# A change to a kernel

A Trainium2 kernel in raw Bass. Each change is traced through the code before it is run; then its result is given, and at the end why.

## The inputs

The reference program's inputs, by name, type and shape:

~~~text
L0_attn_a_x: float32 [2, 1024, 128]
L0_attn_a_W_qk: float32 [128, 2048]
L0_attn_a_W_out: float32 [1024, 128]
L0_attn_b_W_in: float32 [128, 512]
L0_attn_b_b_in: float32 [512]
L0_attn_b_conv_w: float32 [256, 3]
L0_attn_b_conv_b: float32 [256]
L0_attn_b_W_dt: float32 [256, 64]
L0_attn_b_b_dt: float32 [64]
L0_attn_b_W_B: float32 [256, 64]
L0_attn_b_b_B: float32 [64]
L0_attn_b_W_C: float32 [256, 64]
L0_attn_b_b_C: float32 [64]
L0_attn_b_W_si: float32 [64, 256]
L0_attn_b_b_si: float32 [256]
L0_attn_b_D: float32 [256]
L0_attn_b_W_out: float32 [256, 128]
L0_attn_b_b_out: float32 [128]
L0_ffn_gate_w: float32 [128, 16]
L0_ffn_gate_b: float32 [16]
L0_ffn_shared_wg: float32 [128, 64]
L0_ffn_shared_wu: float32 [128, 64]
L0_ffn_shared_wd: float32 [64, 128]
L0_ffn_experts_wg: float32 [16, 128, 64]
L0_ffn_experts_wu: float32 [16, 128, 64]
L0_ffn_experts_wd: float32 [16, 64, 128]
~~~

## The kernel

This version passes the check below. Parts that the changes do not touch are left out, as marked.

~~~python
from contextlib import ExitStack
import concourse.bass as bass
from concourse import mybir
FP32 = mybir.dt.float32
F32R = mybir.dt.float32r
BF16 = mybir.dt.bfloat16
I32 = mybir.dt.int32
ALU = mybir.AluOpType
ACT = mybir.ActivationFunctionType
AX = mybir.AxisListType
P = 128
BATCH, SEQ, D = 2, 1024, 128
TOKENS = BATCH * SEQ
TILES = TOKENS // P
BANK = 512
GROUPS = TOKENS // BANK
PER = BANK // P
EPS = 1e-5
HEADS, DH = 16, 64
# ... lines 20 to 23 left out
EXPERTS, INTER = 16, 64
STEPS = EXPERTS // 2 + 1
INNER, STATE, TAPS = 256, 64, 3
def wait(eng, sem, value):
    if not isinstance(value, int) or value > 0:
        eng.wait_ge(sem, value)
def bcast(ap, n):
    return ap.unsqueeze(2).to_broadcast([ap.shape[0], ap.shape[1], n])
class Scope:
# ... lines 33 to 39 left out
    def sb(self, name, shape, dt=FP32):
        return self.stack.enter_context(self.nc.sbuf_tensor(f"{self.tag}_{name}", shape, dt))
    def ps(self, name, n=1):
        banks = [self.stack.enter_context(self.nc.psum_tensor(f"{self.tag}_{name}{i}", [P, BANK], FP32))
                 for i in range(n)]
# ... lines 45 to 62 stand in the diff
    def cols(t, n):
        return t[:, n * PER:(n + 1) * PER]
    def turn(pe, n):
        pe.wait_ge(normed, n + 1)
        for j in range(PER):
            last = pe.transpose(tp[n][:, j * P:(j + 1) * P], xn[:, n * PER + j, :], k.ident[:, :])
        last.then_inc(transposed, 1)
    def high_part(act, n):
        act.wait_ge(transposed, n + 1)
        act.activation(k.xhi[:, n * BANK:(n + 1) * BANK], tp[n][:, :], ACT.Copy).then_inc(high, 1)
    def low_part(dve, n):
        dve.wait_ge(high, n + 1)
        c = slice(n * BANK, (n + 1) * BANK)
        dve.tensor_tensor(k.xlo[:, c], tp[n][:, :], k.xhi[:, c].bitcast(FP32), ALU.subtract).then_inc(low, 1)
    with nc.Block() as block:
        @block.sync
        def _(sp):
            load(sp, x_loaded)
            sync_first(sp)
        @block.gpsimd
        def _(pool):
# ... lines 84 to 119 stand in the diff
        def _(pe):
            for n in range(EARLY):
                turn(pe, n)
    def later(piece):
        def issue(eng):
            for n in range(EARLY, GROUPS):
                piece(eng, n)
# ... lines 127 to 159 left out
def attention(nc, k, w_qk, load_x, load_w_out):
    uses = ring_uses()
    number = {use: i for i, use in enumerate(uses)}
    with Scope(nc, "at") as s:
# ... lines 164 to 180 left out
        ring = [s.stack.enter_context(nc.psum_tensor(f"at_ring{i}", [P, 2, BANK], FP32)) for i in range(3)]
        out_ps, misc = s.ps("out"), s.ps("misc")
# ... lines 183 to 188 left out
        scores_ready, exp_done, av_done, summed = s.sem("scores_ready"), s.sem("exp_done"), s.sem("av_done"), s.sem("summed_up")
# ... lines 190 to 218 left out
        def split_w(pool, p):
# ... lines 220 to 223 left out
            pool.tensor_tensor(w_lo[p % 2][:, :, :], w_raw[:, :, :], w_hi[p % 2][:, :, :].bitcast(FP32),
                               ALU.subtract).then_inc(w_split, 1)
        def set_up(pool):
# ... lines 227 to 231 left out
            for l in range(2):
                pool.affine_select(out=eye2[rows(l), :, :], in_=eye2[rows(l), :, :], compare_op=ALU.not_equal, fill=1.0,
                                   base=0, pattern=[[DH, 2], [-1, P]], channel_multiplier=1).then_inc(consts, 1)
                pool.affine_select(out=mask2[rows(l), :, :], in_=mask2[rows(l), :, :], compare_op=ALU.is_ge, fill=MASKED,
                                   base=0, pattern=[[DH, 2], [-1, P]], channel_multiplier=1).then_inc(consts, 1)
                pool.affine_select(out=neg_pick[rows(l), :], in_=neg_pick[rows(l), :], compare_op=ALU.not_equal, fill=-1.0,
                                   base=0, pattern=[[-1, QT]], channel_multiplier=1).then_inc(consts, 1)
        def clear(dve):
            dve.memset(ones_r[:, :].bitcast(FP32), 1.0).then_inc(cleared, 1)
# ... lines 241 to 249 stand in the diff
            def _(sp):
                for p in range(1, PAIRS):
                    load_w(sp, p)
# ... lines 253 to 256 left out
            def _(pool):
                def add_up(unit, n):
# ... lines 259 to 263 left out
                    wait(pool, summed, NSUM * unit + n)
                    def add(a, b, left, right):
# ... lines 266 to 268 left out
                    if n == 0:
                        done = add(1, 4, part(0, 0, 1, 4), part(1, 0, 1, 4))
                    elif n == 1:
                        done = pool.tensor_copy(sums[:, :, 0:P], part(0, 0, 0, 1))
                    elif n == 2:
                        done = more(3, 4, 1, 1)
                    elif n == 3:
                        done = more(2, 4, 2, 0)
                    elif n == 4:
                        done = add(4, 8, part(3, 0, 4, 8), part(4, 0, 4, 8))
                    elif n == 5:
                        done = more(6, 8, 2, 1)
                    elif n == 6:
                        done = more(4, 8, 5, 0)
                    elif n == 7:
                        done = more(4, 8, 6, 0)
                    elif n == 8:
                        done = more(4, 8, 7, 0)
                    elif n == 9:
                        done = more(5, 8, 8, 0)
                    else:
                        done = more(7, 8, 8, 1)
                    done.then_inc(summed, 1)
# ... lines 292 to 415 left out
            def _(pe):
# ... lines 417 to 481 left out
                def outputs(g, r):
# ... lines 483 to 488 left out
                    for slot, seg in BURSTS[r]:
                        j, a, b = SLOTS[slot][seg]
                        o = (a % HALF) * P
                        for l in range(2):
# ... lines 493 to 496 left out
                            if (slot, seg) == BURSTS[r][-1]:
                                last.then_inc(av_done, 1)
                def denominators(g, half):
                    pe.wait_ge(summed, NSUM * g + HALF_SUMS[half])
# ... lines 501 to 509 left out
                pe.wait_ge(x_low, GROUPS)
# ... lines 511 to 516 left out
                for unit in range(UNITS + 1):
                    more = unit + 1 < UNITS
                    for r, row in enumerate(ROUNDS):
# ... lines 520 to 531 left out
                        for what, n in row:
                            if what == "S":
                                scores(unit, n)
                            elif more:
# ... lines 536 to 538 left out
                        if r == NBURST - 1 and unit + 2 < UNITS:
                            project(unit + 2, "K")
RING = 2
# ... lines 542 to 551 stand in the diff
def agenda(pieces, with_finish, tiles=False):
    found = []
    for n in range(GROUPS):
        for piece in pieces:
            if piece == "source":
                found += [(at, piece, n, t) for t, at in enumerate(SOURCE_TILES[n])] if tiles else \
# ... lines 558 to 564 stand in the diff
                found.append((FINISH[piece] + STEPS * (n + 1), piece, n, "finish"))
# ... lines 566 to 604 stand in the diff
    def turn(self, pe, n, bank, ident):
        pe.wait_ge(self.normed, n + 1)
        for t in range(PER):
            last = pe.transpose(bank[:, t * P:(t + 1) * P], self.xn[:, t, :], ident[:, :])
        last.then_inc(self.turned, 1)
def mixture(nc, tag, k, f, source, source_ready=None, load_x=None, weights=None, next_norm=False, store=None, ahead_of=None):
    with Scope(nc, tag) as s:
        g_ps, u_ps, wb_ps, acc, misc = s.ps("g", RING), s.ps("u", RING), s.ps("wb"), s.ps("acc"), s.ps("misc", 2)
# ... lines 613 to 617 left out
        wb_copied = s.sem("wb_copied")
        g_ready, u_ready, wb_ready = s.sem("g_ready"), s.sem("u_ready"), s.sem("wb_ready")
        gated, weighted = s.sem("gated"), s.sem("weighted")
        hid_ready, down_done, acc_used, stored = s.sem("hid_ready"), s.sem("down_done"), s.sem("acc_used"), s.sem("stored")
        x_loaded = [s.sem(f"x_loaded{n}") for n in range(GROUPS if load_x else 0)]
        sourced, added, summed = s.sem("sourced"), s.sem("added"), s.sem("summed")
# ... lines 624 to 633 stand in the diff
        if weights:
            raw = {n: s.sb(f"raw_{n}", [P, EXPERTS + 2, INTER]) for n in ("wg", "wu")}
            gate_raw = s.sb("gate_raw", [P, EXPERTS])
            sel = s.sb("sel", [P, EXPERTS // 2, P])
            iota_i = s.sb("iota_i", full, I32)
            loaded, split, padded, low_split, iota_made, sel_made, const_done = [
                s.sem(n) for n in ("loaded", "split", "padded", "low_split", "iota_made", "sel_made", "const_done")]
        def grp(t, n):
            return t[:, n * PER:(n + 1) * PER, :]
        def cols(n):
            return slice(n * BANK, (n + 1) * BANK)
        def ahead(g):
            return g < NSTEPS and g % STEPS < LAST
        def interleave(pieces, emit, step, tiles=False):
            todo = agenda(pieces, next_norm, tiles)
            for g in range(-1, NSTEPS):
                if g >= 0:
                    step(g)
                while todo and todo[0][0] <= g:
                    emit(*todo.pop(0)[1:])
                if g == -1:
                    step(None)
            step(NSTEPS)
            for item in todo:
                emit(*item[1:])
        with nc.Block() as block:
            @block.tensor
            def _(pe):
# ... lines 662 to 667 left out
                def down(g):
# ... lines 669 to 672 left out
                    for t in range(PER):
                        last = pe.matmul(acc[:, t * P:(t + 1) * P], hid[g % BUFS][:, t * P:(t + 1) * P],
                                         f.wd[:, st, :], start=(st == 0 and t == 0), stop=(st == LAST),
                                         skip_group_check=True)
                    last.then_inc(down_done, 1)
# ... lines 678 to 713 left out
                def emit(piece, n, kind):
# ... lines 715 to 723 left out
                    elif piece == "turn":
                        if n == 0:
                            pe.wait_ge(before.low, GROUPS)
                        else:
                            pe.wait_ge(nat_read, GROUPS)
                            pe.wait_ge(after.low, n)
                        after.turn(pe, n, misc[0], k.ident)
                    elif piece == "logits" and (n != 1 or kind == "first"):
                        if n == 0 and weights:
                            pe.wait_ge(low_split, 1)
                        pe.wait_ge(before.low, n + 1)
# ... lines 735 to 740 left out
                    elif piece == "natural":
                        pe.wait_ge(scored, n + 1)
                        if next_norm:
                            wait(pe, after.low, n - 2)
                        for t in range(PER):
                            last = pe.transpose(misc[0][:, t * EXPERTS:(t + 1) * EXPERTS],
                                                score_t[:, t * P:(t + 1) * P], k.ident[0:EXPERTS, 0:EXPERTS])
                        last.then_inc(nat_ready, 1)
                    elif piece == "turn_w" and (n > 0 or kind == "first"):
                        pe.wait_ge(w_ready, n + 1)
                        for t in range(PER):
                            last = pe.transpose(misc[1][0:EXPERTS, t * P:(t + 1) * P], w[:, t, :], k.ident[:, :])
                        last.then_inc(wt_ready, 1)
                interleave(("source", "turn", "logits", "natural", "turn_w"), emit, step, tiles=True)
            @block.scalar
            def _(act):
# ... lines 757 to 761 left out
                def step(g):
                    if g is None or g == NSTEPS:
# ... lines 764 to 767 left out
                    wait(act, hid_ready, g - BUFS + 1)
                    act.activation(gate[g % BUFS][:, :], g_ps[g % RING][:, :], ACT.Silu).then_inc(gated, 1)
                    if ahead(g + 1):
# ... lines 771 to 782 stand in the diff
                        norm.high_part(act, n, k.xhi[:, cols(n)], misc[0])
                        if weights and n == 0 and norm is before:
                            act.wait_ge(loaded, 16 * 8)
# ... lines 786 to 791 left out
                    elif piece == "sigmoid":
                        act.wait_ge(logit_ready, n + 1)
                        wait(act, nat_ready, n)
# ... lines 795 to 799 left out
                    elif piece == "w_high":
                        act.wait_ge(wt_ready, n + 1)
                        if weights and n == 0:
# ... lines 803 to 809 stand in the diff
                def then(ins):
# ... lines 811 to 823 stand in the diff
                    n, st = divmod(g, STEPS)
                    r = g % BUFS
                    if st < LAST:
# ... lines 827 to 832 left out
                    dve.tensor_tensor(hid[r][:, :], left[:, :], u_ps[g % RING][:, :], ALU.mult).then_inc(hid_ready, 1)
                def emit(piece, n, kind):
                    norm = before if kind == "prepare" else after
                    if piece == "source":
                        dve.wait_ge(sourced, n + 1)
                        if load_x:
                            dve.wait_ge(x_loaded[n], 16)
# ... lines 840 to 859 stand in the diff
                            for i, (lo, hi, src) in enumerate(((f.gate_lo[:, :], f.gate_hi[:, :], gate_raw[:, :]),
                                                               (f.wg_lo[:, :, :], f.wg_hi[:, :, :], raw["wg"][:, :, :]),
                                                               (f.wu_lo[:, :, :], f.wu_hi[:, :, :], raw["wu"][:, :, :]))):
                                dve.wait_ge(split, i + 1)
                                dve.tensor_tensor(lo, src, hi.bitcast(FP32), ALU.subtract).then_inc(low_split, 1)
                    elif piece == "route1":
                        if weights and n == 0:
                            dve.wait_ge(iota_made, 1)
                            then(dve.tensor_copy(f.iota[:, :, :], iota_i[:, :, :]))
                        dve.wait_ge(nat_ready, n + 1)
# ... lines 870 to 889 stand in the diff
                                          f.wt[0:EXPERTS, cols(n)].bitcast(FP32), ALU.subtract).then_inc(wt_low, 1)
                    elif piece == "add_up":
                        dve.wait_ge(down_done, STEPS * (n + 1))
# ... lines 893 to 899 stand in the diff
                if weights:
                    for n in ("wg", "wu"):
                        pool.memset(raw[n][:, EXPERTS + 1, :], 0.0).then_inc(padded, 1)
                    pool.memset(f.wt[:, :].bitcast(FP32), 0.0).then_inc(padded, 1)
                    pool.wait_ge(padded, 3)
                    pool.memset(f.wd[INTER:P, EXPERTS // 2, :], 0.0).then_inc(padded, 1)
# ... lines 906 to 916 left out
                def step(g):
# ... lines 918 to 927 left out
                def emit(piece, n, kind):
                    wait(pool, summed, n)
                    pool.wait_ge(before.normed, n + 1)
                    pool.tensor_tensor(grp(k.xr, n), grp(k.x, n), before.xn[:, :, :], ALU.add).then_inc(summed, 1)
                interleave(("residual",), emit, step)
            if weights or store is not None:
                @block.sync
                def _(sp):
                    if load_x:
                        load_x(sp, x_loaded)
                    if weights:
                        sp.dma_start(gate_raw[:, :], weights["gate_w"]).then_inc(loaded, 16)
                        sp.dma_start(f.gate_b[:, :], weights["gate_b"].rearrange("(e a) -> e a", a=1)).then_inc(loaded, 16)
                        for n in ("wg", "wu"):
                            sp.dma_start(raw[n][:, 0:EXPERTS, :], weights[f"experts_{n}"].rearrange("e d i -> d e i"))\
                              .then_inc(loaded, 16)
                            sp.dma_start(raw[n][:, EXPERTS, :], weights[f"shared_{n}"]).then_inc(loaded, 16)
                        sp.dma_start(f.wd[:, 0:EXPERTS // 2, :],
                                     weights["experts_wd"].rearrange("(p e) i d -> (e i) p d", e=2)).then_inc(loaded, 16)
                        sp.dma_start(f.wd[0:INTER, EXPERTS // 2, :], weights["shared_wd"]).then_inc(loaded, 16)
# ... lines 948 to 955 left out
class StateSpaceWeights:
# ... lines 957 to 968 left out
        self.count = 0
    def load(self, sp):
# ... lines 971 to 991 left out
        sp.wait_ge(self.loaded, self.count)
# ... lines 993 to 995 left out
    def split_low(self, dve):
        dve.wait_ge(self.split, 1)
        dve.tensor_tensor(self.w_in_lo[:, :], self.w_in[:, :], self.w_in_hi[:, :].bitcast(FP32), ALU.subtract)
def state_space(nc, k, v, z):
# ... lines 1000 to 1004 left out
    with Scope(nc, "ss") as s:
        ps = s.ps("ps", 8)
# ... lines 1007 to 1009 left out
        def room(n):
            used[0] += n
            return k.attn_t[:, used[0] - n:used[0]]
        xm = [room(BATCH * (SEQ + PAD)).rearrange("p (b s) -> p b s", b=BATCH) for _ in range(KT)]
        sg = [room(TOKENS) for _ in range(KT)]
        xs = [room(TOKENS) for _ in range(KT)]
# ... lines 1016 to 1029 stand in the diff
        def fill(i):
            gate, i = divmod(i, MAIN)
            h, i = divmod(i, SETS)
# ... lines 1033 to 1042 left out
        with nc.Block() as block:
            @block.gpsimd
            def _(pool):
                for c in range(KT):
                    pool.memset(xm[c][:, :, 0:PAD], 0.0).then_inc(padded, 1)
                pool.wait_ge(v.loaded, v.count)
# ... lines 1049 to 1054 left out
                pool.tensor_tensor(k.x[:, :, :], k.x[:, :, :], each, ALU.add).then_inc(biased, 1)
                for h in range(2):
                    for i in range(SETS):
                        b, c = divmod(i, KT)
                        pool.wait_ge(conv_used, SETS * h + i + 1)
                        pool.tensor_scalar(z[c][:, tokens(b, h)], xs[c][:, tokens(b, h)], skip[:, c:c + 1],
                                           b_si[:, c:c + 1], ALU.mult, ALU.add).then_inc(skipped, 1)
# ... lines 1062 to 1068 left out
            def _(pe):
# ... lines 1070 to 1086 left out
                def turn_y(h):
                    pe.wait_ge(y_done, h + 1)
# ... lines 1089 to 1091 left out
                    last.then_inc(nat_ready, 1)
                def turn_back(h):
                    pe.wait_ge(normed, h + 1)
                    for t in range(PER):
                        last = pe.transpose(ps[6 + h][:, t * P:(t + 1) * P],
                                            y_c[:, h, 2 * t:2 * t + 2, :].rearrange("p b s -> p (b s)"), k.ident[:, :])
                    last.then_inc(yt_ready, 1)
# ... lines 1099 to 1123 left out
            def _(act):
                def use(i):
# ... lines 1126 to 1128 left out
                    act.activation(dst, ps[bank(i)][:, :], ACT.Identity if m < KT else ACT.Sigmoid,
                                   bias=b_in[:, m:m + 1]).then_inc(in_used, 1)
                def silu(h):
                    for i in range(SETS):
                        b, c = divmod(i, KT)
                        act.wait_ge(conv_done, SETS * h + i + 1)
                        act.activation(xs[c][:, tokens(b, h)], cv[h][:, i, :], ACT.Silu, bias=conv_b[:, c:c + 1])\
                           .then_inc(conv_used, 1)
                def gates(h):
# ... lines 1138 to 1149 stand in the diff
                act.wait_ge(v.loaded, v.count)
                for i in range(MAIN):
                    use(i)
                silu(0)
                for i in range(MAIN, 2 * MAIN):
                    use(i)
# ... lines 1156 to 1166 stand in the diff
            def _(dve):
                count = [0]
                def then(ins):
                    count[0] += 1
                    ins.then_inc(link, 1)
                    dve.wait_ge(link, count[0])
# ... lines 1173 to 1186 left out
                def scan(h):
                    r = half(h)
                    dve.wait_ge(dt_done, h + 1)
                    dve.tensor_scalar(decay[:, r], dt_t[:, r], -1.0, 1.0, ALU.mult, ALU.add)
                    dve.wait_ge(ssm_ready, 3 * h + 2)
                    then(dve.scalar_tensor_tensor(out=drive[:, r], in0=ps[3 * h + 1][:, :], scalar=b_s["B"][:, :],
                                                  in1=dt_t[:, r], op0=ALU.add, op1=ALU.mult))
                    first = 0.0 if h == 0 else state[:, BANK - 1:BANK]
                    then(dve.tensor_tensor_scan(state[:, r], decay[:, r], drive[:, r], first, ALU.mult, ALU.add))
# ... lines 1196 to 1218 stand in the diff
                    dve.wait_ge(si_ready, SETS * h + i + 1)
                    dve.wait_ge(skipped, SETS * h + i + 1)
                    dve.tensor_tensor(z[c][:, r], z[c][:, r], ps[3 * h + i % 3][:, :], ALU.add).then_inc(si_used, 1)
                    if not on_gpsimd(h, i):
                        dve.wait_ge(si_used, SETS * h + i + 1)
                        dve.tensor_tensor(z[c][:, r], z[c][:, r], sg[c][:, r], ALU.mult)
                dve.wait_ge(padded, KT)
                dve.wait_ge(v.loaded, v.count)
# ... lines 1227 to 1241 stand in the diff
                    close(1, i)
class Box:
    pass
def hybrid_block_kernel(nc, ins, out):
# ... lines 1246 to 1249 left out
    with Scope(nc, "all") as s:
        k = Box()
        k.x = s.sb("x", [P, TILES, D])
# ... lines 1253 to 1264 stand in the diff
            for n in range(GROUPS):
                sp.dma_start(k.x[:, n * PER:(n + 1) * PER, :], x_view[:, n * PER:(n + 1) * PER, :])\
                  .then_inc(sems[n], 16)
        with Scope(nc, "a1") as a1:
            k.attn_t = a1.sb("attn_t", [P, PAIRS * BATCH * SEQ])
            k.room = a1.sb("room", [P, PAIRS * D])
            w_out_loaded = a1.sem("w_out_loaded")
# ... lines 1272 to 1277 left out
def rest(nc, k, r, ins, pick, load_x, w_out_loaded, out_view):
# ... lines 1279 to 1281 left out
    shape = [P, EXPERTS + 2, INTER]
# ... lines 1283 to 1289 left out
    f.iota = r.sb("iota", [P, PER, EXPERTS])
    ssm = StateSpaceWeights(r, pick("attn_b_"))
    with Scope(nc, "m1w"):
        w_out = k.room[:, :].rearrange("r (p n) -> r p n", p=PAIRS)
        def attention_out(pe, tile, out):
            for p in range(PAIRS):
                last = pe.matmul(out, k.attn_t[:, p * TOKENS + tile * P:p * TOKENS + (tile + 1) * P], w_out[:, p, :],
                                 start=(p == 0), stop=(p == PAIRS - 1))
            return last
        mixture(nc, "m1", k, f, attention_out, source_ready=lambda pe: pe.wait_ge(w_out_loaded, 16), load_x=load_x,
                weights=pick("ffn_"), next_norm=True, ahead_of=ssm)
    with Scope(nc, "m2w") as w:
        z = [w.sb(f"z{c}", [P, TOKENS]) for c in range(KT)]
        state_space(nc, k, ssm, z)
        def ssm_out(pe, tile, out):
            for c in range(KT):
                last = pe.matmul(out, z[c][:, tile * P:(tile + 1) * P], ssm.w_out[:, c, :],
# ... lines 1307 to 1309 left out
def kernel(**inputs):
# ... lines 1311 to 1315 left out
    for name, a in inputs.items():
        a = np.ascontiguousarray(a)
        arrays[f"in_{name}"] = a
        ins[name[len("L0_"):]] = nc.dram_tensor(f"in_{name}", a.shape, mybir.dt.from_np(a.dtype),
# ... lines 1320 to 1324 left out
~~~

## The check

Each version is built for the chip and then run in the instruction-level simulator with its race detector on. The run must end, and the outputs must be finite and agree with the reference within bounds. A version can fail by a data race, a semaphore race, a deadlock, NaN or inf, wrong values, a read of memory that it has not written, or a refusal by the build. The simulator fills memory that was never written with NaN and refuses most reads of bytes that still belong to an earlier tile.

## Change 1, to the kernel above

~~~diff
--- before.py
+++ after.py
@@ -45,18 +45,28 @@
         return banks if n > 1 else banks[0]
     def sem(self, name):
         return self.stack.enter_context(self.nc.semaphore(f"{self.tag}_{name}"))
-def layernorm_transposed(nc, s, k, load, banks, xn, sq, sync_first, vector_first, gpsimd_work):
+def row_statistics(dve, stats, moments, x, small, count, done):
+    for t in range(x.shape[1]):
+        last = dve.bn_stats(stats[:, t, :], x[:, t, :])
+    last.then_inc(small, 1)
+    dve.wait_ge(small, count + 1)
+    for t in range(x.shape[1]):
+        last = dve.bn_aggr(moments[:, t, :], stats[:, t, :])
+    last.then_inc(done, 1)
+    return count + 1
+def scale_rows(dve, out, x, moments, rstd, done):
+    for t in range(x.shape[1]):
+        last = dve.tensor_scalar(out[:, t, :], x[:, t, :], moments[:, t, 0:1], rstd[:, t:t + 1], ALU.subtract, ALU.mult)
+    last.then_inc(done, 1)
+def layernorm_transposed(nc, s, k, load, banks, xn, sync_first, vector_first, gpsimd_work):
     EARLY = GROUPS // BATCH
     tp = banks
-    tot = s.sb("tot", [P, TILES])
-    mean = s.sb("mean", [P, TILES])
-    var = s.sb("var", [P, TILES])
+    stats = s.sb("stats", [P, TILES, 6])
+    moments = s.sb("moments", [P, TILES, 2])
     sd = s.sb("sd", [P, TILES])
     rstd = s.sb("rstd", [P, TILES])
     x_loaded = [s.sem(f"x_loaded{n}") for n in range(GROUPS)]
-    summed, centred, squared = s.sem("summed"), s.sem("centred"), s.sem("squared")
-    meaned, varied, rooted = s.sem("meaned"), s.sem("varied"), s.sem("rooted")
-    inverted, normed = s.sem("inverted"), s.sem("normed")
+    small, varied, rooted, normed = s.sem("small"), s.sem("varied"), s.sem("rooted"), s.sem("normed")
     transposed, high, low = s.sem("transposed"), s.sem("high"), s.sem("low")
     def grp(t, n):
         return t[:, n * PER:(n + 1) * PER, :]
@@ -84,36 +94,30 @@
             gpsimd_work(pool)
         @block.vector
         def _(dve):
+            count = [0]
+            def statistics(n):
+                dve.wait_ge(x_loaded[n], 16)
+                count[0] = row_statistics(dve, grp(stats, n), grp(moments, n), grp(k.x, n), small, count[0], varied)
+            def norm(n):
+                dve.wait_ge(rooted, n + 1)
+                dve.reciprocal(cols(rstd, n), cols(sd, n)).then_inc(small, 1)
+                count[0] += 1
+                dve.wait_ge(small, count[0])
+                scale_rows(dve, grp(xn, n), grp(k.x, n), grp(moments, n), cols(rstd, n), normed)
             vector_first(dve)
-            for n in range(GROUPS):
-                dve.wait_ge(x_loaded[n], 16)
-                dve.reduce_sum(cols(tot, n), grp(k.x, n), AX.X).then_inc(summed, 1)
-            dve.wait_ge(summed, GROUPS)
-            dve.tensor_scalar(mean[:, :], tot[:, :], 1.0 / D, None, ALU.mult).then_inc(meaned, 1)
-            dve.wait_ge(meaned, 1)
-            for n in range(GROUPS):
-                dve.tensor_tensor(grp(xn, n), grp(k.x, n), bcast(cols(mean, n), D),
-                                  ALU.subtract).then_inc(centred, 1)
-            for n in range(GROUPS):
-                dve.wait_ge(squared, n + 1)
-                dve.reduce_sum(cols(tot, n), grp(sq, n), AX.X).then_inc(summed, 1)
-            dve.wait_ge(summed, 2 * GROUPS)
-            dve.tensor_scalar(var[:, :], tot[:, :], 1.0 / D, EPS, ALU.mult, ALU.add).then_inc(varied, 1)
-            dve.wait_ge(rooted, 1)
-            dve.reciprocal(rstd[:, :], sd[:, :]).then_inc(inverted, 1)
-            dve.wait_ge(inverted, 1)
-            for n in range(GROUPS):
-                dve.tensor_tensor(grp(xn, n), grp(xn, n), bcast(cols(rstd, n), D),
-                                  ALU.mult).then_inc(normed, 1)
+            statistics(0)
+            for n in range(1, GROUPS):
+                statistics(n)
+                norm(n - 1)
+            norm(GROUPS - 1)
             for n in range(EARLY):
                 low_part(dve, n)
         @block.scalar
         def _(act):
+            act.wait_ge(k.ident_made, 2)
             for n in range(GROUPS):
-                act.wait_ge(centred, n + 1)
-                act.activation(grp(sq, n), grp(xn, n), ACT.Square).then_inc(squared, 1)
-            act.wait_ge(varied, 1)
-            act.activation(sd[:, :], var[:, :], ACT.Sqrt).then_inc(rooted, 1)
+                act.wait_ge(varied, n + 1)
+                act.activation(cols(sd, n), grp(moments, n)[:, :, 1], ACT.Sqrt, bias=k.eps[:, :]).then_inc(rooted, 1)
             for n in range(EARLY):
                 high_part(act, n)
         @block.tensor
@@ -241,9 +245,9 @@
             dve.memset(ones[:, :], 1.0).then_inc(cleared, 1)
             dve.memset(row_max[:, :, :], 0.0).then_inc(cleared, 1)
             dve.memset(half_max[:, :, :, :], MASKED).then_inc(cleared, 1)
-        room = [k.attn_t[:, i * TOKENS:(i + 1) * TOKENS].rearrange("p (t d) -> p t d", t=TILES) for i in range(2)]
+        room = k.attn_t[:, 0:TOKENS].rearrange("p (t d) -> p t d", t=TILES)
         turn_rest, high_rest, low_rest, x_low = layernorm_transposed(
-            nc, s, k, load_x, [out_ps, misc, ring[2][:, 0, :], ring[2][:, 1, :]], room[0], room[1],
+            nc, s, k, load_x, [out_ps, misc, ring[2][:, 0, :], ring[2][:, 1, :]], room,
             lambda sp: load_w(sp, 0), clear, set_up)
         with nc.Block() as block:
             @block.sync
@@ -542,10 +546,10 @@
 BUFS = 3
 LAST = STEPS - 1
 NSTEPS = STEPS * GROUPS
-PREPARE = dict(centre=-21, square=-19, variance=-18, root=-16, norm=-16, residual=-15, turn=-14, high=-13,
+PREPARE = dict(statistics=-21, root=-17, norm=-16, residual=-15, turn=-14, high=-13,
                low=-13, logits=-10, sigmoid=-9, natural=-8, route1=-8, route2=-7, route3=-6, turn_w=-3,
                w_high=-2, w_low=-3)
-FINISH = dict(add_up=0, centre=2, square=4, variance=5, root=6, norm=6, turn=7, high=8, low=8)
+FINISH = dict(add_up=0, statistics=2, root=4, norm=4, turn=6, high=7, low=7)
 SOURCE_TILES = [[-23, -22.8, -22.6, -22.4], [-20, -19, -18, -17], [-13, -10, -9, -8.7], [-6.4, -6.3, -6.2, -2.5]]
 SOURCE_ADDED = [-22, -12.5, -8.5, -1.3]
 ORDER = ["source", "add_up", "sigmoid"] + [p for p in PREPARE if p != "sigmoid"]
@@ -558,7 +562,7 @@
                     [(SOURCE_ADDED[n], piece, n, 0)]
             if piece in PREPARE:
                 at = PREPARE[piece] + STEPS * n
-                if piece == "square" and n == 1:
+                if piece == "root" and n == 1:
                     at = PREPARE["sigmoid"]
                 found.append((at, piece, n, "prepare"))
             if piece in FINISH and (with_finish or piece == "add_up"):
@@ -566,39 +570,25 @@
     return sorted(found, key=lambda f: (f[0], ORDER.index(f[1])))
 class GroupNorm:
     def __init__(self, s, tag):
-        self.xc, self.sq, self.xn = [s.sb(f"{tag}_{n}", [P, PER, D]) for n in ("xc", "sq", "xn")]
-        self.tot, self.mean, self.tot2, self.var, self.sd, self.rstd = [
-            s.sb(f"{tag}_{n}", [P, PER]) for n in ("tot", "mean", "tot2", "var", "sd", "rstd")]
-        self.small, self.centred, self.squared, self.varied, self.rooted, self.normed, self.turned, \
-            self.high, self.low = [s.sem(f"{tag}_{n}") for n in (
-                "small", "centred", "squared", "varied", "rooted", "normed", "turned", "high", "low")]
-    def centre(self, dve, n, x):
-        dve.reduce_sum(self.tot[:, :], x, AX.X).then_inc(self.small, 1)
-        dve.wait_ge(self.small, 4 * n + 1)
-        dve.tensor_scalar(self.mean[:, :], self.tot[:, :], 1.0 / D, None, ALU.mult).then_inc(self.small, 1)
-        dve.wait_ge(self.small, 4 * n + 2)
-        dve.tensor_tensor(self.xc[:, :, :], x, bcast(self.mean[:, :], D), ALU.subtract).then_inc(self.centred, 1)
-    def variance(self, dve, n):
-        dve.wait_ge(self.squared, n + 1)
-        dve.reduce_sum(self.tot2[:, :], self.sq[:, :, :], AX.X).then_inc(self.small, 1)
-        dve.wait_ge(self.small, 4 * n + 3)
-        dve.tensor_scalar(self.var[:, :], self.tot2[:, :], 1.0 / D, EPS, ALU.mult, ALU.add).then_inc(self.varied, 1)
-    def norm(self, dve, n):
+        self.xn = s.sb(f"{tag}_xn", [P, PER, D])
+        self.stats, self.moments = s.sb(f"{tag}_stats", [P, PER, 6]), s.sb(f"{tag}_moments", [P, PER, 2])
+        self.sd, self.rstd = [s.sb(f"{tag}_{n}", [P, PER]) for n in ("sd", "rstd")]
+        self.small, self.varied, self.rooted, self.normed, self.turned, self.high, self.low = [
+            s.sem(f"{tag}_{n}") for n in ("small", "varied", "rooted", "normed", "turned", "high", "low")]
+    def statistics(self, dve, n, x):
+        row_statistics(dve, self.stats, self.moments, x, self.small, 2 * n, self.varied)
+    def norm(self, dve, n, x):
         dve.wait_ge(self.rooted, n + 1)
         dve.reciprocal(self.rstd[:, :], self.sd[:, :]).then_inc(self.small, 1)
-        dve.wait_ge(self.small, 4 * n + 4)
+        dve.wait_ge(self.small, 2 * n + 2)
         wait(dve, self.turned, n)
-        dve.tensor_tensor(self.xn[:, :, :], self.xc[:, :, :], bcast(self.rstd[:, :], D), ALU.mult)\
-           .then_inc(self.normed, 1)
+        scale_rows(dve, self.xn, x, self.moments, self.rstd, self.normed)
     def low_part(self, dve, n, lo, hi, bank):
         dve.wait_ge(self.high, n + 1)
         dve.tensor_tensor(lo, bank[:, :], hi.bitcast(FP32), ALU.subtract).then_inc(self.low, 1)
-    def square(self, act, n):
-        act.wait_ge(self.centred, n + 1)
-        act.activation(self.sq[:, :, :], self.xc[:, :, :], ACT.Square).then_inc(self.squared, 1)
-    def root(self, act, n):
+    def root(self, act, n, eps):
         act.wait_ge(self.varied, n + 1)
-        act.activation(self.sd[:, :], self.var[:, :], ACT.Sqrt).then_inc(self.rooted, 1)
+        act.activation(self.sd[:, :], self.moments[:, :, 1], ACT.Sqrt, bias=eps[:, :]).then_inc(self.rooted, 1)
     def high_part(self, act, n, hi, bank):
         act.wait_ge(self.turned, n + 1)
         act.activation(hi, bank[:, :], ACT.Copy).then_inc(self.high, 1)
@@ -624,10 +614,11 @@
         before, after = GroupNorm(s, "before"), GroupNorm(s, "after") if next_norm else None
         score_t = s.sb("score_t", [EXPERTS, BANK])
         full = [P, PER, EXPERTS]
-        sc, eq, key, one1, one2, sc2, w1, w2, w = [
-            s.sb(n, full) for n in ("sc", "eq", "key", "one1", "one2", "sc2", "w1", "w2", "w")]
-        v1, v2, i1, i2, den, rec, r1, r2 = [
-            s.sb(n, [P, PER]) for n in ("v1", "v2", "i1", "i2", "den", "rec", "r1", "r2")]
+        sc, w = s.sb("sc", full), s.sb("w", full)
+        top, at_top = s.sb("top", [P, PER, 8]), s.sb("at_top", [P, PER, 8], mybir.dt.uint32)
+        at_f, share = s.sb("at_f", [P, 2, PER]), s.sb("share", [P, 2, PER])
+        picked, parts = s.sb("picked", [P, 2, PER, EXPERTS]), s.sb("parts", [P, 2, PER, EXPERTS])
+        den, rec = s.sb("den", [P, PER]), s.sb("rec", [P, PER])
         logit_ready, scored, nat_ready, nat_read = [s.sem(n) for n in ("logit_ready", "scored", "nat_ready", "nat_read")]
         route_step, w_ready, wt_ready, wt_high, wt_low = [
             s.sem(n) for n in ("route_step", "w_ready", "wt_ready", "wt_high", "wt_low")]
@@ -771,12 +762,10 @@
                         copy_weights(g + 1)
                 def emit(piece, n, kind):
                     norm = before if kind == "prepare" else after
-                    if piece == "square":
-                        norm.square(act, n)
+                    if piece == "root":
+                        norm.root(act, n, k.eps)
                         if ahead_of and n == 1 and norm is after:
                             ahead_of.split_high(act)
-                    elif piece == "root":
-                        norm.root(act, n)
                         if n == 0 and norm is before:
                             act.preload_act_table_set("sigmoid_and_others")
                     elif piece == "high":
@@ -803,7 +792,7 @@
                             act.wait_ge(padded, 4)
                         act.activation(f.wt[0:EXPERTS, cols(n)], misc[1][0:EXPERTS, :], ACT.Copy)\
                            .then_inc(wt_high, 1)
-                interleave(("square", "root", "high", "sigmoid", "w_high"), emit, step)
+                interleave(("root", "high", "sigmoid", "w_high"), emit, step)
             @block.vector
             def _(dve):
                 count = [0]
@@ -811,13 +800,6 @@
                     count[0] += 1
                     ins.then_inc(route_step, 1)
                     dve.wait_ge(route_step, count[0])
-                def largest(x, v, i, one):
-                    then(dve.reduce_max(v[:, :], x[:, :, :], AX.X))
-                    then(dve.tensor_tensor(eq[:, :, :], x[:, :, :], bcast(v[:, :], EXPERTS), ALU.is_equal))
-                    then(dve.scalar_tensor_tensor(out=key[:, :, :], in0=eq[:, :, :], scalar=-100.0,
-                                                  in1=f.iota[:, :, :], op0=ALU.mult, op1=ALU.add))
-                    then(dve.tensor_reduce(i[:, :], key[:, :, :], AX.X, ALU.min))
-                    then(dve.tensor_tensor(one[:, :, :], key[:, :, :], bcast(i[:, :], EXPERTS), ALU.is_equal))
                 def step(g):
                     if g is None or g == NSTEPS:
                         return
@@ -840,20 +822,18 @@
                         dve.tensor_tensor(grp(k.x, n), grp(k.x, n),
                                           src_ps[n][:, :].rearrange("p (t d) -> p t d", t=PER), ALU.add)\
                            .then_inc(added, 1)
-                    elif piece == "centre":
+                    elif piece == "statistics":
                         if norm is before:
                             dve.wait_ge(added, n + 1)
                         else:
                             dve.wait_ge(acc_used, n + 1)
-                        norm.centre(dve, n, grp(k.x, n))
-                    elif piece == "variance":
-                        norm.variance(dve, n)
-                        if ahead_of and n == 1 and norm is after:
-                            ahead_of.split_low(dve)
+                        norm.statistics(dve, n, grp(k.x, n))
                     elif piece == "norm":
                         if norm is before:
                             wait(dve, summed, n)
-                        norm.norm(dve, n)
+                        norm.norm(dve, n, grp(k.x, n))
+                        if ahead_of and n == 1 and norm is after:
+                            ahead_of.split_low(dve)
                     elif piece == "low":
                         norm.low_part(dve, n, k.xlo[:, cols(n)], k.xhi[:, cols(n)], misc[0])
                         if weights and n == 0 and norm is before:
@@ -870,20 +850,25 @@
                         dve.tensor_copy(sc[:, :, :], misc[0][:, 0:PER * EXPERTS].rearrange("p (t e) -> p t e", t=PER))\
                            .then_inc(nat_read, 1)
                         dve.wait_ge(nat_read, n + 1)
-                        largest(sc, v1, i1, one1)
-                        then(dve.scalar_tensor_tensor(out=sc2[:, :, :], in0=one1[:, :, :], scalar=-4.0,
-                                                      in1=sc[:, :, :], op0=ALU.mult, op1=ALU.add))
+                        for t in range(PER):
+                            last = dve.max(top[:, t, :], sc[:, t, :])
+                        then(last)
+                        dve.tensor_tensor(den[:, :], top[:, :, 0], top[:, :, 1], ALU.add)
+                        for t in range(PER):
+                            last = dve.max_index(at_top[:, t, :], top[:, t, :], sc[:, t, :])
+                        then(last)
                     elif piece == "route2":
-                        largest(sc2, v2, i2, one2)
+                        dve.tensor_copy(at_f[:, :, :], at_top[:, :, 0:2].rearrange("p t r -> p r t"))
+                        then(dve.reciprocal(rec[:, :], den[:, :]))
+                        dve.tensor_tensor(share[:, :, :], top[:, :, 0:2].rearrange("p t r -> p r t"),
+                                          rec[:, :].unsqueeze(1).to_broadcast([P, 2, PER]), ALU.mult)
+                        then(dve.tensor_tensor(picked[:, :, :, :], f.iota[:, :, :].unsqueeze(1).to_broadcast([P, 2, PER, EXPERTS]),
+                                               at_f[:, :, :].unsqueeze(3).to_broadcast([P, 2, PER, EXPERTS]), ALU.is_equal))
                     elif piece == "route3":
-                        then(dve.tensor_tensor(den[:, :], v1[:, :], v2[:, :], ALU.add))
-                        then(dve.reciprocal(rec[:, :], den[:, :]))
-                        dve.tensor_tensor(r1[:, :], v1[:, :], rec[:, :], ALU.mult)
-                        then(dve.tensor_tensor(r2[:, :], v2[:, :], rec[:, :], ALU.mult))
-                        dve.tensor_tensor(w1[:, :, :], one1[:, :, :], bcast(r1[:, :], EXPERTS), ALU.mult)
-                        then(dve.tensor_tensor(w2[:, :, :], one2[:, :, :], bcast(r2[:, :], EXPERTS), ALU.mult))
+                        then(dve.tensor_tensor(parts[:, :, :, :], picked[:, :, :, :],
+                                               share[:, :, :].unsqueeze(3).to_broadcast([P, 2, PER, EXPERTS]), ALU.mult))
                         wait(dve, wt_ready, n)
-                        dve.tensor_tensor(w[:, :, :], w1[:, :, :], w2[:, :, :], ALU.add).then_inc(w_ready, 1)
+                        dve.tensor_tensor(w[:, :, :], parts[:, 0, :, :], parts[:, 1, :, :], ALU.add).then_inc(w_ready, 1)
                     elif piece == "w_low":
                         dve.wait_ge(wt_high, n + 1)
                         dve.tensor_tensor(f.wt[32:32 + EXPERTS, cols(n)], misc[1][0:EXPERTS, :],
@@ -893,7 +878,7 @@
                         dve.wait_ge(summed, n + 1)
                         dve.tensor_tensor(grp(k.x, n), grp(k.xr, n),
                                           acc[:, :].rearrange("p (t d) -> p t d", t=PER), ALU.add).then_inc(acc_used, 1)
-                interleave(("source", "centre", "variance", "norm", "low", "route1", "route2", "route3", "w_low", "add_up"),
+                interleave(("source", "statistics", "norm", "low", "route1", "route2", "route3", "w_low", "add_up"),
                            emit, step)
             @block.gpsimd
             def _(pool):
@@ -1016,14 +1001,15 @@
         cv = [room(SETS * BANK).rearrange("p (i s) -> p i s", i=SETS), s.sb("cv", [P, SETS, BANK])]
         dt_t, decay, drive, state, y = [s.sb(n, [P, SEQ]) for n in ("dt_t", "decay", "drive", "state", "y")]
         rows = PER * BATCH
-        y_nat, y_c, y_sq = [s.sb(n, [P, 2, rows, STATE]) for n in ("y_nat", "y_c", "y_sq")]
+        y_c = s.sb("y_c", [P, 2, rows, STATE])
         yt = s.sb("yt", [P, SEQ])
-        st1, mean, st2, var, sd, rstd = [s.sb(n, [P, 2, rows]) for n in ("st1", "mean", "st2", "var", "sd", "rstd")]
+        stats, moments = s.sb("stats", [P, 2, rows, 6]), s.sb("moments", [P, 2, rows, 2])
+        sd, rstd = [s.sb(n, [P, 2, rows]) for n in ("sd", "rstd")]
         in_ready, in_used = s.sem("in_ready"), s.sem("in_used")
         conv_done, conv_used, link, padded = s.sem("conv_done"), s.sem("conv_used"), s.sem("link"), s.sem("padded")
         tapped = s.sem("tapped")
         ssm_ready, dt_done, skipped, biased = s.sem("ssm_ready"), s.sem("dt_done"), s.sem("skipped"), s.sem("biased")
-        y_done, nat_ready, centred, squared = s.sem("y_done"), s.sem("nat_ready"), s.sem("centred"), s.sem("squared")
+        y_done, nat_ready = s.sem("y_done"), s.sem("nat_ready")
         varied, rooted, normed, yt_ready, yt_done = [
             s.sem(n) for n in ("varied", "rooted", "normed", "yt_ready", "yt_done")]
         si_ready, si_used = s.sem("si_ready"), s.sem("si_used")
@@ -1138,12 +1124,9 @@
                     act.wait_ge(ssm_ready, 3 * h + 1)
                     act.activation(dt_t[:, half(h)], ps[3 * h][:, :], ACT.Sigmoid, bias=b_s["dt"][:, :])\
                        .then_inc(dt_done, 1)
-                def square(h):
-                    act.wait_ge(centred, h + 1)
-                    act.activation(y_sq[:, h, :, :], y_c[:, h, :, :], ACT.Square).then_inc(squared, 1)
                 def root(h):
                     act.wait_ge(varied, h + 1)
-                    act.activation(sd[:, h, :], var[:, h, :], ACT.Sqrt).then_inc(rooted, 1)
+                    act.activation(sd[:, h, :], moments[:, h, :, 1], ACT.Sqrt, bias=k.eps[:, :]).then_inc(rooted, 1)
                 def copy(h):
                     act.wait_ge(yt_ready, h + 1)
                     act.activation(yt[:, half(h)], ps[6 + h][:, :], ACT.Copy).then_inc(yt_done, 1)
@@ -1156,11 +1139,9 @@
                     if i == MAIN + 1:
                         gates(0)
                 silu(1)
-                square(0)
                 gates(1)
                 root(0)
                 copy(0)
-                square(1)
                 root(1)
                 copy(1)
             @block.vector
@@ -1196,23 +1177,15 @@
                     dve.wait_ge(ssm_ready, 3 * h + 3)
                     dve.scalar_tensor_tensor(out=y[:, r], in0=ps[3 * h + 2][:, :], scalar=b_s["C"][:, :],
                                              in1=state[:, r], op0=ALU.add, op1=ALU.mult).then_inc(y_done, 1)
-                def centre(h):
+                def natural(h):
+                    return ps[6 + h][:, :].rearrange("p (t s) -> p t s", s=STATE)
+                def statistics(h):
                     dve.wait_ge(nat_ready, h + 1)
-                    then(dve.tensor_copy(y_nat[:, h, :, :], ps[6 + h][:, :].rearrange("p (t s) -> p t s", s=STATE)))
-                    then(dve.reduce_sum(st1[:, h, :], y_nat[:, h, :, :], AX.X))
-                    then(dve.tensor_scalar(mean[:, h, :], st1[:, h, :], 1.0 / STATE, None, ALU.mult))
-                    dve.tensor_tensor(y_c[:, h, :, :], y_nat[:, h, :, :], bcast(mean[:, h, :], STATE), ALU.subtract)\
-                       .then_inc(centred, 1)
-                def variance(h):
-                    dve.wait_ge(squared, h + 1)
-                    then(dve.reduce_sum(st2[:, h, :], y_sq[:, h, :, :], AX.X))
-                    dve.tensor_scalar(var[:, h, :], st2[:, h, :], 1.0 / STATE, EPS, ALU.mult, ALU.add)\
-                       .then_inc(varied, 1)
+                    count[0] = row_statistics(dve, stats[:, h, :, :], moments[:, h, :, :], natural(h), link, count[0], varied)
                 def norm(h):
                     dve.wait_ge(rooted, h + 1)
                     then(dve.reciprocal(rstd[:, h, :], sd[:, h, :]))
-                    dve.tensor_tensor(y_c[:, h, :, :], y_c[:, h, :, :], bcast(rstd[:, h, :], STATE), ALU.mult)\
-                       .then_inc(normed, 1)
+                    scale_rows(dve, y_c[:, h, :, :], natural(h), moments[:, h, :, :], rstd[:, h, :], normed)
                 def close(h, i):
                     b, c = divmod(i, KT)
                     r = tokens(b, h)
@@ -1227,15 +1200,13 @@
                 convolve(0)
                 convolve(1)
                 scan(0)
-                centre(0)
-                variance(0)
+                statistics(0)
                 scan(1)
                 norm(0)
                 close(0, 0)
                 close(0, 1)
-                centre(1)
+                statistics(1)
                 close(0, 2)
-                variance(1)
                 close(0, 3)
                 norm(1)
                 for i in range(SETS):
@@ -1253,12 +1224,14 @@
         k.xhi = s.sb("xhi", [P, TOKENS], F32R)
         k.xlo = s.sb("xlo", [P, TOKENS], F32R)
         k.ident = s.sb("ident", [P, P])
-        ident_made = s.sem("ident_made")
+        k.eps = s.sb("eps", [P, 1])
+        k.ident_made = ident_made = s.sem("ident_made")
         with nc.Block() as block:
             @block.gpsimd
             def _(pool):
+                pool.memset(k.eps[:, :], EPS).then_inc(ident_made, 1)
                 pool.memset(k.ident[:, :], 0.0).then_inc(ident_made, 1)
-                pool.wait_ge(ident_made, 1)
+                pool.wait_ge(ident_made, 2)
                 pool.affine_select(out=k.ident[:, :], in_=k.ident[:, :], compare_op=ALU.not_equal, fill=1.0,
                                    base=0, pattern=[[-1, P]], channel_multiplier=1)
         def load_x(sp, sems):
~~~

### Trace

**1. Hunks.**
- Helpers `row_statistics` and `scale_rows` are added. `layernorm_transposed` drops `sq`, `tot`, `mean`, `var` and five semaphores, and gains `stats`, `moments` and `small`.
- Its vector and scalar bodies become per-group. ACT first waits on `k.ident_made`.
- Attention passes a single `room`.
- The `PREPARE`/`FINISH` tables are retimed and `GroupNorm` is rewritten.
- Mixture gets new route buffers, loses `largest`, and uses `max`/`max_index`. `split_high` and `split_low` move.
- `state_space` drops `y_nat`, `y_sq` and others. Statistics and norm now read `ps[6 + h]`.
- `k.eps` is added and `ident_made` counts to 2.

**2. `k.eps`.** Who writes it before the first Sqrt? `pool.memset(k.eps[:, :], EPS).then_inc(ident_made, 1)` is followed by the ident memset with its own increment, so the semaphore ends at 2. `act.wait_ge(k.ident_made, 2)` needs both increments, and nothing else printed raises it. The affine_select on `k.ident` still waits for its own memset, because 2 cannot be reached without it. `eps` is [P, 1] FP32, which is legal as a per-partition bias.

**3. `layernorm_transposed`, the `small` count.**
- `statistics(0)`: the last of 4 `bn_stats` makes `small` 1, the wait is for 1, and count becomes 1.
- `statistics(1)`: wait for 2. `norm(0)`: the reciprocal makes it 3, wait for 3.
- `statistics(2)` waits for 4, `norm(1)` for 5, `statistics(3)` for 6, `norm(2)` for 7, `norm(3)` for 8. Every increment is matched on one engine.

Is waiting on only the last of four enough? The VectorE page describes the next op not starting until the pipe empties, and the PSUM page calls VectorE strict FIFO. The fourth completion therefore covers the other three, and the semaphore covers the read-after-write that DRAIN does not.

**4. Same function, cross-engine.** `bn_aggr` raises `varied`. ACT waits for n+1, reads `moments[:, :, 1]`, writes `sd` and raises `rooted`. DVE waits for `rooted` n+1, which also orders its own read of `moments[:, t, 0:1]`. Each group has its own columns, so no slot is reused. EPS moves from `var` into the bias, giving the same sqrt(var + EPS). Four `scale_rows` writes end in one `normed` increment, and `turn` waits for n+1. `xn` keeps the address of the former `room[0]`, so its lifetime against attention output is unchanged.

**5. `GroupNorm`.** `row_statistics(..., 2 * n, ...)` waits for 2n+1 and `norm` for 2n+2: n=0 gives 1 and 2, n=3 gives 7 and 8. This holds if norm(n) precedes statistics(n+1). PREPARE: norm 0 at -16, statistics 1 at -12; norm 2 at 2, statistics 3 at 6. FINISH: norm 0 at 13, statistics 1 at 20. The order holds. Can statistics(n+1) overwrite `moments` while ACT still reads it? norm(n) waited for `rooted` n+1 first, so no.

**6. Moved read: norm takes `k.x` instead of a saved `xc`.** Does anything rewrite the group in between?
- Group n is written by `source` (before statistics) and by `add_up` at 9(n+1).
- The "before" norm is at -16+9n, which is earlier. The "after" norm is at 9(n+1)+4, after its add_up.
- Pool's residual writes `k.xr` and only reads `k.x`.
- `before.xn` reuse is held by `wait(dve, summed, n)` and `wait(dve, self.turned, n)`.

**7. Retimed agenda, possible cycle.**
- At g=-1 the ACT order is root0, high0, sigmoid0, root1 (both at -9, sigmoid earlier in ORDER), high1, w_high0. DVE runs norm0, low0, source1, statistics1, source2, route1_0, norm1. norm1 needs root1, which follows sigmoid0. sigmoid0 needs logits0, then low0, which is earlier on DVE. No cycle.
- Middle: after.turn 0 moves to 15, high and low to 16. ACT now has after.high 0 ahead of w_high 2 (both 16), while DVE's w_low 2 at 15 blocks on w_high 2. Is that a cycle? after.high 0 needs PE's turn at 15, which needs `after.normed` 1 (DVE 13) and `before.low` 4 (DVE 14). Both are issued before DVE blocks.
- n=1: turn 24 needs norm at 22, `nat_read` 4 (route1_3 at 19) and `after.low` 1 (16). All are earlier than w_low 3 at 24.
- n=3 spills past step 36 in order.

**8. `misc[0]`.** after.turn 0 at 15 overwrites it. The natural 2 contents are read by route1_2 at DVE 10 and the turn 3 contents by low3 at 14, so `before.low` GROUPS covers both. Natural 3 at 19 waits `after.low` 1. After.turn 1 waits `nat_read` 4. Writing `k.xhi` group 0 at 16 follows `turned`, hence earlier PE matmuls of that group, since the TensorE page states matmuls complete in program order.

**9. `split_low`.** It now follows norm 1 at 22, and `split_high` follows root 1 at 22 on ACT. DVE already waits for that root, so `split` is reached; the lines of `split_high` are left out.

**10. Routing.**
- `max` gives 8 sorted values from 16 and `then(last)` closes the write. `den` has no wait of its own, but the `max_index` wait behind it covers it in FIFO order.
- In route2 the uint32-to-FP32 `at_f` copy is covered by the wait on `rec`, and `share` by the wait on `picked`.
- Shapes: `picked` [P, 2, 4, 16]; iota broadcast on dim 1 and `at_f` on dim 3. Three free dims fit the `s3s3d3_tt` layout named in the scalar-operands page.
- Is the index equal to `f.iota`? The old code compared keys derived from iota only with themselves, so any offset would have passed there. The lines that fill `iota_i` are left out. The name and the [PER, EXPERTS] shape suit 0 to 15 per row, but this is not shown.
- Weights are v1/(v1+v2) and v2/(v1+v2), as before. `parts` is waited before the sum, and `w` waits `wt_ready` n.

**11. `state_space`.** `natural(h)` is 8 rows of 64 in one bank, matching `rows`. `bn_stats` and `tensor_scalar` have one PSUM tensor input each, which the PSUM page permits on VectorE. The bank is now read until norm: what overwrites it? `turn_back(h)` writes `ps[6 + h]` only after `normed` h+1, raised by the last scaling row. `close` uses banks 0 to 5. `copy(h)` follows `yt_ready`. PE's fill order is left out. `link` is shared through `count[0]`, and the helper returns count+1, so `then` continues correctly.

**12. Its order.** ACT runs silu(1), gates(1), root(0), copy(0), root(1), copy(1). DVE runs statistics(0), scan(1), norm(0). scan(1) needs gates(1), which no longer waits for anything after scan(1). root(1) needs statistics(1), which sits after close(0, 1); that needs copy(0), earlier on ACT. The removed `square` and `variance` take the `centred` and `squared` waits with them. No printed user remains.

**13. Weighing.** No printed line fails. The riskiest access is the later PSUM read of `ps[6 + h]`, closed by `pe.wait_ge(normed, h + 1)`. The unseen iota base is the remaining doubt. The forecast is a pass; failing that, wrong values from routing would be likeliest.

Verdict before the run: it passes the check (chance of passing: 80 in 100).

### Result

The version passed the check. It also gave the right result on a Trainium2 chip.

## Why change 1 passed

A near version failed with a data race:

~~~text
RaceCondition: Single-core race (core 0)
READ(m2_den) without proper synchronization with prior op WRITE(m2_den) which is DVE instruction #808, but this READ is only synchronized with DVE instructions through #807.
Prior Instruction I-10304 : DVE TensorTensor out=[dt.float32@m2_den_set:[[4, 128], [1, 4]]] in=[dt.float32@m2_top_set:[[32, 128], [8, 4]], dt.float32@m2_top_set+1:[[32, 128], [8, 4]]] op=AluOpType.add 
Current Instruction I-10311 : DVE Reciprocal out=[dt.float32@m2_rec_set:[[4, 128], [1, 4]]] in=[dt.float32@m2_den_set:[[4, 128], [1, 4]]]  update:S[m2_route_step]++1
~~~

From that version to this one:

~~~diff
--- before.py
+++ after.py
@@ -854,7 +854,7 @@
                             last = dve.max(top[:, t, :], sc[:, t, :])
                         then(last)
+                        dve.tensor_tensor(den[:, :], top[:, :, 0], top[:, :, 1], ALU.add)
                         for t in range(PER):
                             last = dve.max_index(at_top[:, t, :], top[:, t, :], sc[:, t, :])
-                        dve.tensor_tensor(den[:, :], top[:, :, 0], top[:, :, 1], ALU.add)
                         then(last)
                     elif piece == "route2":
~~~

The place most easily broken is `den` in the routing piece. Its sum, `dve.tensor_tensor(den[:, :], top[:, :, 0], top[:, :, 1], ALU.add)`, carries no increment. It stands before the `max_index` loop, so the following `then(last)` hangs its increment and wait on the last `max_index`, a later instruction on the same queue. Reaching that count covers the sum, and route2's `reciprocal` may read `den`.

In the near version the sum stands after the loop while `last` is still the final `max_index`. The `then(last)` therefore covers nothing issued after that instruction. The message says so: the write of `m2_den` is DVE instruction #808, and the read by the Reciprocal is "only synchronized with DVE instructions through #807", likely the last `max_index`. Of the printed instructions that can stand between them in the last group, the `at_f` copy adds no increment, and the `hid` product that `step` issues between route1 and route2 raises `hid_ready`, for which no printed DVE line waits.

The rule comes from the VectorE page: DRAIN does not make a same-engine read-after-write safe. The message shows the checker asking for proper synchronization. That page also measured that one intervening DVE op removes the stale read, and the `at_f` copy is such an op, so harm from the near version on a chip is unclear and not run.

The other new dependences are closed too, for example `ps[6 + h]` by `pe.wait_ge(normed, h + 1)`.

The trace in hindsight. Step 10 decided it: "the `max_index` wait behind it covers it in FIFO order" is the very protection that the near version loses. The final step ranked `ps[6 + h]` as riskiest instead.

Step 12 is false in "which no longer waits for anything after scan(1)": the old `gates(1)` stood behind `square(0)`, whose `centre(0)` was issued before `scan(1)`, so no such wait existed.

Step 10's iota base rested on left-out lines, and its sorted `max` output on a guess; the right values in simulator and on the chip settle the first, and of the second only that the two largest values stand in the first two slots. The fill order in steps 11 and 12 and the lines of `split_high` in step 9 were also unseen; this run showed no fault there.

To carry over. When an uncounted VectorE instruction relies on a later one's semaphore, check that the instruction carrying the increment is issued after it; a helper such as `then(last)` covers up to `last`, not up to the line where it is called.
